# A change to a kernel

A Trainium2 kernel in raw Bass. Each change is traced through the code before it is run; then its result is given, and at the end why.

## The inputs

From the reference program:

~~~python
kernel_name = 'mk_adj_ffn_d2_adj_r2_33fd1d'
~~~

The reference program's inputs, by name, type and shape:

~~~text
x: float32 [128, 64, 128]
adj: float32 [128, 64, 64]
L0_gnn_weight: float32 [128, 128]
L0_gnn_bias: float32 [128]
L0_ffn_ln1_w: float32 [128]
L0_ffn_ln2_w: float32 [128]
L0_ffn_wq: float32 [128, 128]
L0_ffn_wk: float32 [64, 128]
L0_ffn_wv: float32 [64, 128]
L0_ffn_wo: float32 [128, 128]
L0_ffn_router_w: float32 [8, 128]
L0_ffn_w1: float32 [8, 341, 128]
L0_ffn_w2: float32 [8, 128, 341]
L0_ffn_w3: float32 [8, 341, 128]
L1_gnn_weight: float32 [128, 128]
L1_gnn_bias: float32 [128]
L1_ffn_router_w1: float32 [128, 64]
L1_ffn_router_b1: float32 [64]
L1_ffn_router_w2: float32 [64, 6]
L1_ffn_router_b2: float32 [6]
L1_ffn_expert_w1: float32 [6, 128, 128]
L1_ffn_expert_b1: float32 [6, 128]
L1_ffn_expert_w2: float32 [6, 128, 128]
L1_ffn_expert_b2: float32 [6, 128]
L1_ffn_expert_w3: float32 [6, 128, 128]
L1_ffn_expert_b3: float32 [6, 128]
~~~

## The kernel

This version passes the check below. Parts that the changes do not touch are left out, as marked.

~~~python
from contextlib import ExitStack
import numpy as np
import concourse.bass as bass
from concourse import mybir
P = 128
NB, NN, C = 128, 64, 128
TOK = NB * NN
TG = 4
GT = TG * P
NG = TOK // GT
GR = GT // NN
NH, HD = 4, 32
NE0, HID = 8, 341
HIDP = HID + 1
KC = 3
NE1, RH = 6, 64
R = 2 * P
MB = TOK // R
REG = MB + 1
DUM = NE0 * REG
NBLK = (2 * TOK + NE0 * (R - 1)) // R
NDUM = NE0
ROWS = (DUM + NDUM) * R
# ... lines 24 to 26 left out
LEAD, LOOPED = 16, 60
# ... lines 28 to 49 left out
        self.sem, self.names = sem, names.split()
# ... lines 51 to 58 left out
def build(nc, x, adj_t, gnn0_w, gnn0_b, ln1, ln2, wqkv, wo, router0, w13, w2, gnn1_w, gnn1_b,
          r1_w1, r1_b1, r1_w2, r1_b2, e_w1, e_b1, e_w2, e_b2, e_w3, e_b3, consts, out):
    f32, f32r, bf16 = mybir.dt.float32, mybir.dt.float32r, mybir.dt.bfloat16
    u32, i32 = mybir.dt.uint32, mybir.dt.int32
    ALU, ACT, AX = mybir.AluOpType, mybir.ActivationFunctionType, mybir.AxisListType
    V, S, T, G = nc.vector, nc.scalar, nc.tensor, nc.gpsimd
    SCALE = float(HD) ** -0.5
    slots_in = nc.dram_tensor("slots_in", (ROWS, C), f32, kind="Internal").ap()
# ... lines 67 to 70 left out
    def two_tiles(row):
        return slots_in[bass.ds(row, R), :].rearrange("(t p) c -> p t c", p=P)
    with ExitStack() as whole:
# ... lines 74 to 77 left out
        sb, sem = sb_in(whole), sem_in(whole)
        all_banks = whole.enter_context(nc.psum_tensor("banks", [P, 8 * 512], f32))
        banks = [all_banks[:, i * 512:(i + 1) * 512] for i in range(8)]
        cst = sb("cst", [P, C_N])
        ident = cst[:, C_ID:C_ID + P]
        iota8 = cst[:, C_IOTA:C_IOTA + 8]
        base_all = sb("base_all", [P, NG * TG, C])
        slots_all = sb("slots_all", [P, NG, 2 * TG], u32)
# ... lines 86 to 98 stand in the diff
        with ExitStack() as ctx:
            sb, sem = sb_in(ctx), sem_in(ctx)
            f_all = sb("f_all", [P, NG * TG, C])
            gw, gb, wo_sb = sb("gw", [P, C]), sb("gb", [P, C]), sb("wo_sb", [P, C])
            one_raw, one2, gb2 = sb("one_raw", [NN, P]), sb("one2", [NN, P], f32r), sb("gb2", [NN, P], f32r)
            rw = sb("rw", [P, NE0])
            rws = sb("rws", [P, NE0])
            wq_raw = sb("wq_raw", [P, 576])
            wq_hi, wq_lo = sb("wq_hi", [P, 576], f32r), sb("wq_lo", [P, 576], f32r)
            trib, oneb = sb("trib", [P, P], bf16), sb("oneb", [P, P], bf16)
# ... lines 109 to 127 left out
            sel, carry, carry_b = sb("sel", [P, TG, 8], bf16), sb("carry", [P, 8]), sb("carry_b", [P, 8], bf16)
            carry_f, full = sb("carry_f", [P, 8], bf16), sb("full", [1, 8])
# ... lines 130 to 152 left out
            B_RANK = 7
            B_SC = 1
# ... lines 155 to 160 stand in the diff
                             "rank wh wl")
            router = Steps(sem("router"), "lg top topi topf oh carb sel rk ssum dtop ohr car slotf slot keep")
            def sweep(engine, body):
                for i in range(EVEN):
                    body([i - k if i >= k else None for k in range(DEEP + 1)])
                with engine.Fori(EVEN, NG) as i:
                    body([i - k for k in range(DEEP + 1)])
# ... lines 168 to 174 stand in the diff
                    if isinstance(i, int):
                        g = [n if 0 <= n < NG else None for n in g]
# ... lines 177 to 179 left out
                with engine.Fori(EVEN // 2, NG // 2) as j:
                    for u in range(2):
                        step(j * 2 + u, u)
                for i in range(NG, NG + DEEP):
# ... lines 184 to 201 left out
            with nc.Block() as block:
                @block.sync
                def _(sp):
                    def load_x(g):
                        if has(g - 1):
                            sp.wait_ge(at["st0"], g)
                        sp.dma_start(base_all[:, bass.ds(g * TG, TG), :], x[bass.ds(g * GT, GT), :].rearrange("(t p) c -> p t c", p=P)).then_inc(ld_x, 16)
# ... lines 209 to 229 left out
                    for k in range(NDUM):
                        sp.dma_start(two_tiles((DUM + k) * R), zrow[:, :].unsqueeze(1).broadcast_to([P, 2, C])).then_inc(zero_fill, 16)
                    for e in range(NE0):
                        sp.dma_start(two_tiles(e * REG * R), zrow[:, :].unsqueeze(1).broadcast_to([P, 2, C])).then_inc(zero_fill, 16)
                    with sp.Fori(2, NG - 1) as g:
                        load_adj(g)
                        load_x(g + 1)
                    load_adj(NG - 1)
# ... lines 238 to 243 stand in the diff
                    G.memset(mhalf[:, :, :], -0.5).then_inc(pool_w, 1)
                    G.memset(one_raw[:, :], 0.0).then_inc(pool_w, 1)
                    G.memset(zrow[:, :], 0.0).then_inc(zeroed, 1)
# ... lines 247 to 273 left out
                    def rms(g):
                        if g is not None:
                            pool.wait_ge(at["ssv"], g + 1)
                            if has(g - 1):
                                pool.wait_ge(at["flat"], g)
                                pool.wait_ge(router.sem, router.at("lg", g - 1))
                            G.tensor_tensor(rr2[:, :], ssv[:, :], mhalf[:, 0, :], ALU.pow).then_inc(at["rms"], 1)
                    def sc(n, g, p):
                        if g is not None:
                            if n == 0:
                                if first(g):
                                    pool.wait_ge(zero_fill, 16 * (NDUM + NE0))
                                pool.wait_ge(at["flat"], g + 1)
                                pool.wait_ge(router.sem, router.at("slot", g))
                                G.tensor_tensor(spare2[:, :], mhalf[:, 0, 0:1], mhalf[:, 0, 0:1], ALU.add)
                            G.indirect_dma_start(
                                out=slots_in, out_offset=bass.IndirectOffsetOnAxis(ap=slot_now0[p][:, n:n + 1], axis=0),
                                in_=flat[p][:, n // 2, :], in_offset=None, bounds_check=ROWS - 1).then_inc(scattered[p], 16)
# ... lines 292 to 305 left out
                def _(act):
# ... lines 307 to 338 left out
                    def hi(g):
                        if g is not None:
# ... lines 341 to 343 left out
                            S.activation(hT_hi[:, :], banks[B_HT][:, :], ACT.Copy).then_inc(at["hi"], 1)
                    def vd(g):
                        if g is not None:
# ... lines 347 to 356 left out
                            S.activation(vg[NN:P, :, 1, :, 33:65], vp[NN:P], ACT.Copy).then_inc(at["vd"], 1)
                    def exp(g):
                        if g is not None:
# ... lines 360 to 362 left out
                            S.activation(pr[:, :, :, :], sc[:, :, :, :], ACT.Exp, scale=SCALE).then_inc(at["exp"], 1)
# ... lines 364 to 371 left out
                    def yTc(g):
                        if g is not None:
# ... lines 374 to 376 left out
                            S.activation(yT[:, :, :], banks[B_YT][:, :], ACT.Copy).then_inc(at["yTc"], 1)
# ... lines 378 to 385 left out
                    def flat_(g, p):
                        if g is not None:
                            act.wait_ge(at["rms"], g + 1)
                            if has(g - 2):
                                act.wait_ge(scattered[p], pair(g, p) * (2 * TG) - 16 * 2 * TG)
                            for t in range(TG):
                                last = S.activation(flat[p][:, t, :], f2[:, t, :], ACT.Copy, scale=rr2[:, t:t + 1])
                            last.then_inc(at["flat"], 1)
                    def f2Tc(g):
                        if g is not None:
# ... lines 396 to 398 left out
                            S.activation(f2T[:, :, :], banks[B_F2T][:, :], ACT.Copy).then_inc(at["f2Tc"], 1)
                    def body(g, p, i):
                        vd(g[4])
                        hp_(g[3])
# ... lines 403 to 408 stand in the diff
                        xn_(g[1])
                        prTc(g[4])
# ... lines 411 to 413 left out
                    act.wait_ge(router.sem, router.at("dtop", NG - 1))
                    S.activation(top_all[:, :, :], top_all[:, :, :], ACT.Exp)
                @block.vector
                def _(dve):
                    def weights():
# ... lines 419 to 422 left out
                        V.tensor_scalar(wq_raw[:, :], wq_raw[:, :], ln[:, 0:1], None, ALU.mult).then_inc(dve_w, 1)
                        V.tensor_scalar(rws[:, :], rw[:, :], ln[:, 1:2], None, ALU.mult).then_inc(dve_w, 1)
                        dve.wait_ge(dve_w, 2)
                        V.tensor_tensor(gb2[NN // 2:, :], gb[NN // 2:NN, :], gb2[NN // 2:, :].bitcast(f32), ALU.subtract).then_inc(dve_w, 1)
# ... lines 427 to 429 left out
                        V.tensor_copy(oneb[:, :], cst[:, C_ONE:C_ONE + P]).then_inc(dve_w, 1)
# ... lines 431 to 433 left out
                        V.tensor_tensor(wq_lo[:, :], wq_raw[:, :], wq_hi[:, :].bitcast(f32), ALU.subtract).then_inc(dve_w, 1)
# ... lines 435 to 456 left out
                    def nm0(g):
                        if g is not None:
# ... lines 459 to 461 left out
                            V.scalar_tensor_tensor(nm_a[:, :], mv_a[:, :, 0], -1.0, rs_a[:, :], ALU.mult, ALU.mult).then_inc(at["nm0"], 1)
                    def degc(g):
                        if g is not None:
                            dve.wait_ge(at["deg"], g + 1)
                            V.tensor_scalar(deg_all[:, bass.ds(g * TG, TG)], banks[B_DEG][:, 0:TG * NN].rearrange("p (t e) -> p t e", t=TG)[:, :, 0], 1e-5, None, ALU.add).then_inc(at["degc"], 1)
# ... lines 467 to 500 left out
                    def lo(g):
                        if g is not None:
                            dve.wait_ge(at["hi"], g + 1)
                            V.tensor_tensor(hT_lo[:, :], banks[B_HT][:, :], hT_hi[:, :].bitcast(f32), ALU.subtract).then_inc(at["lo"], 1)
# ... lines 505 to 578 left out
                    def ssv_(g):
                        if g is not None:
# ... lines 581 to 583 left out
                            V.tensor_scalar(ssv[:, :], ss[:, :], 1.0 / C, 1e-6, ALU.mult, ALU.add).then_inc(at["ssv"], 1)
                    def lg_(g):
                        if g is not None:
                            dve.wait_ge(at["rms"], g + 1)
                            dve.wait_ge(at["logits"], g + 1)
                            V.tensor_tensor(lg[:, :, :], banks[B_LOGITS][:, 0:TG * NN].rearrange("p (t e) -> p t e", t=TG)[:, :, 0:8],
                                            rr2[:, :].unsqueeze(2).broadcast_to([P, TG, 8]), ALU.mult).then_inc(router.sem, 1)
# ... lines 591 to 619 left out
                    def carb(g):
                        if g is not None:
# ... lines 622 to 626 left out
                            V.tensor_copy(carry_b[:, :], carry[:, :]).then_inc(router.sem, 1)
# ... lines 628 to 636 left out
                    def dtop_(g):
                        if g is not None:
                            dve.wait_ge(router.sem, router.at("top", g))
                            V.tensor_tensor(top_all[:, bass.ds(g * TG, TG), :], top[:, :, :], top[:, :, 0:1].broadcast_to([P, TG, 8]), ALU.subtract).then_inc(router.sem, 1)
                    def rk(g):
                        if g is not None:
# ... lines 643 to 648 stand in the diff
                            V.tensor_tensor(ohr[:, :, :, :], oh[:, :, :, :], rank[:, :, :].unsqueeze(2).broadcast_to([P, TG, 2, 8]), ALU.mult).then_inc(router.sem, 1)
                    def slotf_(g):
# ... lines 651 to 653 left out
                    def slot(g, p):
                        if g is not None:
                            dve.wait_ge(router.sem, router.at("slotf", g))
                            if has(g - 2):
                                dve.wait_ge(scattered[p], pair(g, p) * (2 * TG) - 16 * 2 * TG)
                            V.tensor_copy(slot_now0[p][:, :], slotf[:, :]).then_inc(router.sem, 1)
                            V.tensor_copy(slots_f[:, bass.ds(g, 1), :].rearrange("p o s -> p (o s)"), slotf[:, :]).then_inc(router.sem, 1)
                    def body(g, p, i):
# ... lines 662 to 686 left out
                        lo(g[2])
                        f2_(g[4])
                        sub(g[3])
                        nm0(g[0])
# ... lines 691 to 696 stand in the diff
                        qs(g[2])
                        qc(g[2])
# ... lines 699 to 703 left out
                    def link(ins):
                        n[0] += 1
                        ins.then_inc(dve_t, 1)
                        dve.wait_ge(dve_t, n[0])
# ... lines 708 to 715 stand in the diff
                    link(V.tensor_copy(nblk[:, :], cnti[:, :]))
                    link(V.tensor_copy(table[:, 0, 0:8], cst[0:1, C_IOTA:C_IOTA + 8]))
                @block.tensor
                def _(pe):
# ... lines 720 to 761 left out
                    def hT(g):
                        if g is not None:
# ... lines 764 to 767 left out
                            elif exists(g - 1):
                                pe.wait_ge(at["hi"], g)
                                pe.wait_ge(at["lo"], g)
# ... lines 771 to 990 left out
                    def rank(g):
                        if g is not None:
# ... lines 993 to 995 left out
                                pe.wait_ge(at["degc"], g + 5)
                            elif exists(g - 1):
# ... lines 998 to 1004 stand in the diff
                                last = T.matmul(bank[:, (t + 1) * 8:TG * 8], oneb[:, :],
                                                sel[:, t:t + 1, :].broadcast_to([P, TG - 1 - t, 8]), start=False, stop=t == TG - 2)
# ... lines 1007 to 1022 left out
                        y(g[4])
                        gnn(g[1])
                        rank(g[5])
# ... lines 1026 to 1040 stand in the diff
            padded, real, gated = sem("padded"), sem("real_slots"), sem("gated")
            xT_done, first_done, rest_done, h_done, y_done = (sem(n) for n in ("pe_xT", "pe_first", "pe_rest", "pe_h", "pe_y"))
            hi_done, silu_done, silu_rest = sem("hi_done"), sem("silu_done"), sem("silu_rest")
            lo_done, prod_done, y_copied = sem("lo_done"), sem("prod_done"), sem("y_copied")
# ... lines 1045 to 1051 left out
            mhalf = sb("mhalf1", [P, NG * TG])
# ... lines 1053 to 1130 left out
            def later(g, n):
                return None if isinstance(g, int) and g < n else g
# ... lines 1133 to 1153 left out
            with nc.Block() as block:
                @block.sync
                def _(sp):
                    row_reg = nc.alloc_register(mybir.EngineType.SP, "row")
                    def row_of(k):
                        sp.reg_load(row_reg, table[0:1, 1, bass.ds(k, 1)])
                        return sp.snap(row_reg, min_val=0, max_val=ROWS - R)
                    exp_reg = nc.alloc_register(mybir.EngineType.SP, "expert")
                    def expert_of(k):
                        sp.reg_load(exp_reg, table[0:1, 0, bass.ds(k, 1)])
                        return sp.snap(exp_reg, min_val=0, max_val=NE0 - 1)
                    def weights_of(e, k, u):
                        if live_prior(k, 4):
                            sp.wait_ge(w_lo_done, k - 3)
# ... lines 1168 to 1189 stand in the diff
                            sp.wait_ge(y_copied, k - 6)
                            sp.dma_start(slots_out[bass.ds((k - 7) * R, R), :].rearrange("(t p) c -> p t c", p=P),
                                         ys[:, (u - 7) % 2, :, :]).then_inc(st[(u - 7) % 2], 16)
                    def lda(g, p):
                        if g is not None:
# ... lines 1195 to 1198 left out
                            src = adj_t[bass.ds(g * GT, GT), :].rearrange("(t b m) n -> b m t n", b=2, m=NN)
# ... lines 1200 to 1211 left out
                    def store(g):
                        if g is not None:
                            sp.wait_ge(at["ob"], g + 1)
                            sp.dma_start(out[bass.ds(g * GT, GT), :].rearrange("(t p) c -> p t c", p=P), ob[:, :, :]).then_inc(stored, 16)
                    def body(g, p):
                        lda(later(g[0], 2), p[0])
# ... lines 1218 to 1220 left out
                    def zero_rows(e):
                        row = sp.value_load(fill[0:1, e:e + 1], min_val=0, max_val=ROWS - R)
# ... lines 1223 to 1231 stand in the diff
                    sweep(sp, body)
                    sp.wait_ge(stored, 16 * NG)
# ... lines 1234 to 1243 stand in the diff
                                G.memset(gate[:, :, :], 0.0).then_inc(zeroed, 1)
                    def weights():
# ... lines 1246 to 1260 left out
                        for low, w, high in ((ew1_lo, ew1, ew1_hi), (rw1_lo, rw1, rw1_hi), (eb3_s, eb3, eb3_hi)):
                            G.tensor_tensor(low[:, :], w[:, :], high[:, :].bitcast(f32), ALU.subtract).then_inc(prepared, 1)
# ... lines 1263 to 1265 left out
                    def gt(n, g, p):
                        if g is not None:
# ... lines 1268 to 1277 left out
                            if isinstance(g, int) and g < 2:
                                pool.wait_ge(y_copied, 20 + n if g == 0 else 40 + n if n < 4 else LOOPED - 4 + n)
                            G.indirect_dma_start(out=rows[p][:, n, :], out_offset=None, in_=slots_out[0:filled(g) * R, :],
                                                 in_offset=bass.IndirectOffsetOnAxis(ap=slot_now[p][:, n:n + 1], axis=0),
                                                 bounds_check=filled(g) * R - 1).then_inc(gathered[p], 16)
# ... lines 1283 to 1300 left out
                    def body(g, p):
# ... lines 1302 to 1309 left out
                        rstd0(None if isinstance(g[1], int) and g[1] == 1 else g[1])
# ... lines 1311 to 1315 left out
                    weights()
                    sweep(pool, body)
# ... lines 1318 to 1326 stand in the diff
                            act.wait_ge(h_done, k - 1)
# ... lines 1328 to 1335 stand in the diff
                                act.wait_ge(h_done, k - 1)
                            S.activation(xT_hi[:, u % 2, :], banks[0][:, 0:R], ACT.Copy, scale=ln[:, 1:2]).then_inc(hi_done, 1)
                        if live(k, 1):
                            par = (u - 1) % 2
                            act.wait_ge(first_done, k)
                            if live_prior(k, 3):
                                act.wait_ge(prod_done, k - 2)
                            S.activation(act1[:, par, 0:2, :].rearrange("p c r -> p (c r)"), banks[1 + 3 * par][:, :], ACT.Silu).then_inc(silu_done, 1)
                            act.wait_ge(rest_done, k)
                            S.activation(act1[0:widths[2], par, 2, :], banks[2 + 3 * par][0:widths[2], 0:R], ACT.Silu).then_inc(silu_rest, 1)
                        if live(k + 1, 0):
                            weight_hi(k + 1, (u + 1) % 4)
                    def ra(n, g):
                        if g is not None:
                            act.wait_ge(per["a"].sem, per["a"].at(f"a{n}", g))
                            reused(act, "b", n, g)
                            S.activation(h1[n % 3][:, :], banks[B_A[n]][:, :], ACT.Relu, bias=eb1[:, n:n + 1]).then_inc(per["ra"].sem, 1)
                    def rb(n, g):
                        if g is not None:
                            act.wait_ge(per["b"].sem, per["b"].at(f"b{n}", g))
                            reused(act, "m", n, g)
                            S.activation(h2[n % 3][:, :], banks[B_B[n]][:, :], ACT.Relu, bias=eb2[:, n:n + 1]).then_inc(per["rb"].sem, 1)
                    def tT_(g):
                        if g is not None:
# ... lines 1360 to 1362 left out
                            S.activation(tT[:, :, :], banks[B_AT][:, :], ACT.Copy).then_inc(at["tT"], 1)
                    def hi(g, p):
                        if g is not None:
# ... lines 1366 to 1368 left out
                            S.activation(f3_hi[p][:, :], banks[B_F3T][:, :], ACT.Copy).then_inc(at["hi"], 1)
                    def rhr(g):
                        if g is not None:
# ... lines 1372 to 1374 left out
                            S.activation(rhT[:, :], banks[B_RH][0:RH, :], ACT.Relu, bias=rb1[:, :]).then_inc(at["rhr"], 1)
                    def etop_(g):
                        if g is not None:
# ... lines 1378 to 1380 left out
                            S.activation(etop[:, :, :], dtop[:, :, :], ACT.Exp).then_inc(at["etop"], 1)
                    def ep_(g):
                        if g is not None:
# ... lines 1384 to 1386 left out
                            S.activation(ep[:, :], dp[:, :], ACT.Exp).then_inc(at["ep"], 1)
                    def gTc(g, p):
                        if g is not None:
# ... lines 1390 to 1394 left out
                            S.activation(gateS[p][:, :], banks[B_GATET][0:24, :], ACT.Copy).then_inc(at["gTc"], 1)
# ... lines 1396 to 1427 left out
                def _(dve):
                    made = [0]
                    def link(ins):
                        made[0] += 1
                        ins.then_inc(tabled, 1)
                        dve.wait_ge(tabled, made[0])
# ... lines 1434 to 1476 left out
                    def block_of(k, u):
                        if live(k, 3):
                            dve.wait_ge(y_done, k - 2)
                            if live_prior(k, 5):
                                dve.wait_ge(st[(u - 3) % 2], half(k - 5, u - 5))
                            if isinstance(k, int) and k == 4:
                                table_of_blocks(4)
                            V.tensor_copy(ys[:, (u - 3) % 2, :, :].rearrange("p t c -> p (t c)"), banks[7][:, 0:2 * C]).then_inc(y_copied, 1)
                        if live(k, 0):
                            dve.wait_ge(hi_done, k + 1)
                            if live_prior(k, 2):
                                dve.wait_ge(h_done, k - 1)
                            if isinstance(k, int) and 0 <= k - AHEAD < TG:
                                t = k - AHEAD
                                if t < TG - 1:
                                    dve.wait_ge(tile_aT, t + 1)
                                else:
                                    dve.wait_ge(at["aT"], 1)
                                V.tensor_copy(tT[:, t, :], banks[0][:, R:R + P]).then_inc(tile_tT if t < TG - 1 else at["tT"], 1)
                            if isinstance(k, int) and 0 <= k - AHEAD - 1 < TG:
# ... lines 1497 to 1504 stand in the diff
                            if live_prior(k, 3):
                                dve.wait_ge(y_done, k - 2)
                            V.tensor_tensor(prod[0:widths[2], par, 2, :], banks[2 + 3 * par][0:widths[2], R:2 * R], act1[0:widths[2], par, 2, :], ALU.mult)
                            dve.wait_ge(silu_done, k)
                            dve.wait_ge(h_done, k)
                            V.tensor_tensor(prod[:, par, 0:2, :].rearrange("p c r -> p (c r)"), banks[3 + 3 * par][:, :],
                                            act1[:, par, 0:2, :].rearrange("p c r -> p (c r)"), ALU.mult).then_inc(prod_done, 1)
                    NS = NG * 2 * TG
# ... lines 1513 to 1515 left out
                    blk_i, at_row = gate_bc[1][:, 4, 3 * NS:4 * NS].bitcast(i32), gate_bc[1][:, 5, 0:NS]
                    slots = slots_f[:, :, :].rearrange("p g s -> p (g s)")
                    def real_slots(step):
                        if step == 0:
                            V.tensor_tensor(lt, slots.unsqueeze(2).broadcast_to([P, NS, 8]),
                                            cst[:, C_BASE + 1:C_BASE + 9].unsqueeze(1).broadcast_to([P, NS, 8]), ALU.is_ge).then_inc(real, 1)
# ... lines 1522 to 1528 left out
                        elif step == 3:
                            V.tensor_copy(blk, blk_i).then_inc(real, 1)
                            dve.wait_ge(real, 5)
                            V.scalar_tensor_tensor(col, blk, -float(R), slots, ALU.mult, ALU.add).then_inc(real, 1)
                            V.scalar_tensor_tensor(at_row, e_of, -float(REG), blk, ALU.mult, ALU.add).then_inc(real, 1)
# ... lines 1534 to 1542 left out
                        else:
                            dve.wait_ge(real, 10)
                            V.scalar_tensor_tensor(slots_all[:, :, :].rearrange("p g s -> p (g s)"), e_of, float(R), col, ALU.mult, ALU.add).then_inc(real, 1)
                    def held(n):
                        V.memset(spare2[:, n:n + 1], 0.0)
                    def pick(g, p):
                        if g is not None:
# ... lines 1550 to 1552 left out
                            V.tensor_copy(gate_now[p][:, :], gates_all[:, bass.ds(g, 1), :].rearrange("p o s -> p (o s)")).then_inc(at["pick"], 1)
# ... lines 1554 to 1635 left out
                    def lo(g, p):
                        if g is not None:
                            dve.wait_ge(at["hi"], g + 1)
                            if has(g - 2):
                                dve.wait_ge(per["a"].sem, per["a"].at("a5", g - 2))
                            V.tensor_tensor(f3_lo[p][:, :], banks[B_F3T][:, :], f3_hi[p][:, :].bitcast(f32), ALU.subtract).then_inc(at["lo"], 1)
# ... lines 1642 to 1693 left out
                    def pk_(g):
                        if g is not None:
                            dve.wait_ge(router.sem, router.at("zr", g))
                            V.tensor_tensor(pk[:, :, :], etop[:, :, 0:2], zr[:, :].unsqueeze(2).broadcast_to([P, TG, 2]), ALU.mult).then_inc(router.sem, 1)
                    def dp_(g):
                        if g is not None:
# ... lines 1700 to 1702 left out
                            V.tensor_tensor(dp[:, :], pk[:, :, 1], pk[:, :, 0], ALU.subtract).then_inc(router.sem, 1)
# ... lines 1704 to 1711 left out
                    def rk1(g):
                        if g is not None:
                            dve.wait_ge(router.sem, router.at("rk0", g))
                            V.tensor_tensor(rk[:, :, 1], ep[:, :], rk[:, :, 0], ALU.mult).then_inc(router.sem, 1)
                    def ohr_(g):
                        if g is not None:
                            dve.wait_ge(router.sem, router.at("rk1", g))
                            V.tensor_tensor(ohr[:, :, :, :], oh[:, :, :, :], rk[:, :, :].unsqueeze(3).broadcast_to([P, TG, 2, 8]), ALU.mult).then_inc(router.sem, 1)
# ... lines 1720 to 1730 left out
                    def glo_(g):
                        if g is not None:
                            dve.wait_ge(router.sem, router.at("ghi", g))
                            V.tensor_tensor(gate[:, :, 8:16].bitcast(f32r), gate[:, :, 24:32], gate[:, :, 0:8], ALU.subtract).then_inc(router.sem, 1)
                    def ob_(g):
                        if g is not None:
# ... lines 1737 to 1739 left out
                            V.tensor_tensor(ob[:, :, :], banks[B_OT][:, :].rearrange("p (t c) -> p t c", t=TG), base_all[:, bass.ds(g * TG, TG), :],
                                            ALU.add).then_inc(at["ob"], 1)
                    def body(g, p):
                        pick(later(g[0], 2), p[0])
                        var1(later(g[2], 1))
                        add0(later(g[1], 2), p[1])
# ... lines 1746 to 1752 stand in the diff
                        m(0, g[3], p[3])
                        m(1, g[3], p[3])
                        scale(later(g[1], 1), p[1])
# ... lines 1756 to 1759 left out
                        xn_(later(g[1], 1))
# ... lines 1761 to 1780 left out
                    def gates_of_all(step):
# ... lines 1782 to 1785 left out
                        elif step == 1:
                            dve.wait_ge(gated, 2)
                            V.scalar_tensor_tensor(two, total, 1e-9, two, ALU.mult, ALU.add).then_inc(gated, 1)
                            dve.wait_ge(gated, 3)
                            V.reciprocal(share, two).then_inc(gated, 1)
                        else:
                            dve.wait_ge(gated, 4)
                            V.tensor_tensor(gates_all[:, :, :].rearrange("p g (t k) -> p (g t) k", k=2), top_all[:, :, 0:2],
                                            share.unsqueeze(2).broadcast_to([P, NG * TG, 2]), ALU.mult).then_inc(gated, 1)
                    def ahead(k):
# ... lines 1796 to 1816 left out
                        elif k == LOOPED + 2:
# ... lines 1818 to 1820 left out
                        elif k == LOOPED + 3:
                            scale(0, 0)
                        elif k == LOOPED + 4:
                            xn_(0)
                        elif k == LOOPED + 9:
                            add0(1, 1)
                        elif k == LOOPED + 10:
                            st1(0)
                            mv1(0)
# ... lines 1830 to 1837 stand in the diff
                    def block_and_ahead(k, u):
                        block_of(k, u)
                        if isinstance(k, int):
# ... lines 1841 to 1845 left out
                def _(pe):
                    experts = [nc.alloc_register(mybir.EngineType.PE, f"expert{u}") for u in range(4)]
                    def expert(u):
                        return pe.snap(experts[u], min_val=0, max_val=NE0 - 1)
                    def first_group(t):
# ... lines 1851 to 1858 left out
                        if 0 <= t < TG:
                            T.matmul(banks[0][:, R:R + P], xn[:, t, :], adjt[0][:, t, :], start=True, stop=True).then_inc(tile_aT if t < TG - 1 else at["aT"], 1)
                        if 1 <= t <= TG:
                            T.matmul(banks[0][:, R + P:R + 2 * P], tT[:, t - 1, :], gw[:, :], start=True, stop=True).then_inc(tile_gnn if t < TG else at["gnn"], 1)
# ... lines 1863 to 1868 left out
                    def block_of(k, u):
                        if live(k, 0):
                            pe.wait_ge(ld[u], quarter(k, u))
                            if live_prior(k, 1):
                                pe.wait_ge(lo_done, k)
                            if isinstance(k, int):
                                first_group(k - AHEAD)
                            for t in range(2):
                                last = T.transpose(banks[0][:, t * P:(t + 1) * P], xs[:, u, t, :], ident)
                            last.then_inc(xT_done, 1)
                        if live(k, 1):
                            par = (u - 1) % 2
                            pe.wait_ge(lo_done, k)
                            pe.wait_ge(w_lo_done, k)
                            if live_prior(k, 3):
                                pe.wait_ge(prod_done, k - 2)
                            hidden(par, 1 + 3 * par, 0, 0, 0)
                            hidden(par, 1 + 3 * par, 1, 0, 1).then_inc(first_done, 1)
                            hidden(par, 2 + 3 * par, 0, 0, 2)
                            hidden(par, 2 + 3 * par, 1, 1, 2).then_inc(rest_done, 1)
                            hidden(par, 3 + 3 * par, 0, 1, 0)
                            hidden(par, 3 + 3 * par, 1, 1, 1).then_inc(h_done, 1)
                        if live(k, 2):
                            e, par = expert((u - 2) % 4), u % 2
                            pe.wait_ge(prod_done, k - 1)
                            if live_prior(k, 3):
                                pe.wait_ge(y_copied, k - 2)
                            if isinstance(k, int) and k == 3:
                                pe.wait_ge(tabled, TABLE)
                                for n in range(2):
                                    T.matmul(banks[7][0:1, R + n * NBLK:R + (n + 1) * NBLK], entry[:, n, 0:1], ident[:, 0:NBLK], start=True, stop=True)
                            for t in range(2):
                                for c in range(KC):
                                    last = T.matmul(banks[7][:, t * P:(t + 1) * P], prod[0:widths[c], par, c, t * P:(t + 1) * P],
                                                    w2_sb[0:widths[c], bass.ds(e * (KC * C) + c * C, C)], start=c == 0, stop=c == KC - 1)
                            last.then_inc(y_done, 1)
                        if live(k, 0):
                            if isinstance(k, int) and k == NE0:
                                pe.wait_ge(tabled, TABLE + 2)
                            pe.reg_load(experts[u], table[0:1, 0, bass.ds(k, 1)])
                    def fill_up(n):
                        for k in range(n):
                            T.matmul(banks[3][:, 0:2 * P], ident, cst[:, 0:2 * P], start=True, stop=True)
# ... lines 1912 to 1938 left out
                    def rh(g, p):
                        if g is not None:
                            if FIRST_F3 == "rh":
                                pe.wait_ge(at["lo"], g + 1)
                            for q, (ww, ff) in enumerate(((rw1_hi, f3_hi), (rw1_hi, f3_lo), (rw1_lo, f3_hi))):
                                last = T.matmul(banks[B_RH][0:RH, :], ww[:, :], ff[p][:, :], start=q == 0, stop=q == 2)
                            last.then_inc(at["rh"], 1)
# ... lines 1946 to 1951 stand in the diff
                                last = T.matmul(banks[B_LOGITS][:, t * 8:t * 8 + 8], rhT[:, t * P:(t + 1) * P], rw2[:, :], start=True, stop=True)
                            last.then_inc(at["logits"], 1)
# ... lines 1954 to 1961 left out
                    def a(n, g, p):
                        if g is not None:
                            if FIRST_F3 == f"a{n}":
                                pe.wait_ge(at["lo"], g + 1)
# ... lines 1966 to 2022 left out
                    def body(g, p):
# ... lines 2024 to 2037 left out
                        f3T(later(g[0], 1))
# ... lines 2039 to 2045 left out
                        b(5, g[1])
                        c(0, g[1])
# ... lines 2048 to 2059 stand in the diff
    half = HD // 2
    def swapped(w):
        return w.reshape(-1, 2, half, C)[:, ::-1].reshape(-1, C)
# ... lines 2063 to 2065 left out
    w13 = np.zeros((C, NE0, 2, HIDP), np.float32)
    w13[:, :, 0, :HID] = a["L0_ffn_w1"].transpose(2, 0, 1)
    w13[:, :, 1, :HID] = a["L0_ffn_w3"].transpose(2, 0, 1)
    w2 = np.zeros((NE0, KC * P, C), np.float32)
# ... lines 2070 to 2098 left out
~~~

## The check

Each version is built for the chip and then run in the instruction-level simulator with its race detector on. The run must end, and the outputs must be finite and agree with the reference within bounds. A version can fail by a data race, a semaphore race, a deadlock, NaN or inf, wrong values, a read of memory that it has not written, or a refusal by the build. The simulator fills memory that was never written with NaN and refuses most reads of bytes that still belong to an earlier tile.

## Change 1, to the kernel above

~~~diff
--- before.py
+++ after.py
@@ -86,13 +86,16 @@
         gates_all = sb("gates_all", [P, NG, 2 * TG])
         w_raw, ld_wr = sb("w_raw", [P, 4, 2 * HIDP]), [sem(f"ld_expert{u}") for u in range(4)]
         ln = sb("ln", [P, 2])
+        w_hi, w_lo = sb("w_hi", [P, 2, 2 * HIDP], f32r), sb("w_lo", [P, 2, 2 * HIDP], f32r)
+        w_hi_done, w_lo_done = sem("w_hi_done"), sem("w_lo_done")
         w2_sb = sb("w2_sb", [P, NE0 * KC * C])
         deg_all = sb("deg_all", [P, NG * TG])
-        table, due = sb("table", [1, 2, NBLK], i32), sb("due", [1, 8], i32)
+        table, due = sb("table", [1, 2, NBLK], i32), sb("due", [1, 2, 8], i32)
+        due_at = [[], []]
         top_all = sb("top_all", [P, NG * TG, 8])
         flat = [sb(f"flat{i}", [P, TG, C]) for i in range(2)]
         zrow, slot_now0 = sb("zrow", [P, C]), [sb(f"slot_now{i}", [P, 2 * TG], u32) for i in range(2)]
-        zero_fill, zero_fill2 = sem("zero_fill"), sem("zero_fill2")
+        zero_fill, early_due = sem("zero_fill"), sem("early_due")
         scattered = [sem(f"scattered{i}") for i in range(2)]
         fill = sb("fill", [1, 8], i32)
         slots_f, nblk = sb("slots_f", [P, NG, 2 * TG]), sb("nblk", [P, 8])
@@ -155,6 +158,8 @@
             DEEP = 5
             EVEN = 8
             LAST_STEP = "keep"
+            EARLY = NG - 3
+            due_groups = ((EARLY + 1) // 2, EARLY // 2)
             at = signals(sem, "st0 mv0 var0 rstd0 nm0 xn deg degc gnnT tT gnn x1 st1 mv1 var1 rstd1 nmr hp f "
                              "hT hi lo pq pqs pk pks qc qs kc ks qr kr v vd "
                              "scores max sub exp prT prTc y rden yn yT yTc wo f2 base ssq ssv rms flat f2T f2Tc logits "
@@ -168,7 +173,7 @@
                 for i in range(NG, NG + DEEP):
                     body([i - k if i - k < NG else None for k in range(DEEP + 1)])
             def but_last(g):
-                return None if isinstance(g, int) and g == NG - 1 else g
+                return None if isinstance(g, int) and g >= NG - 2 else g
             def sweep2(engine, body):
                 def step(i, u):
                     g = [i - k for k in range(DEEP + 1)]
@@ -238,6 +243,10 @@
                     for e in range(4):
                         sp.dma_start(w_raw[:, e, :], w13[:, e * 2 * HIDP:(e + 1) * 2 * HIDP]).then_inc(ld_wr[e], 16)
                     sp.wait_ge(ld_w2, 16)
+                    sp.wait_ge(early_due, 3)
+                    for p, groups in enumerate(due_groups):
+                        for k in range(NE0):
+                            due_at[p].append(sp.value_load(due[0:1, p, k:k + 1], min_val=16 * 2 * TG * groups, max_val=16 * TG * NG))
                 @block.gpsimd
                 def _(pool):
                     G.memset(adjt[:, :, :], 0.0).then_inc(zeroed, 1)
@@ -403,6 +412,9 @@
                         yTc(g[5])
                         hi(g[3])
                         f_(g[3])
+                        if isinstance(g[5], int) and g[5] == NG - 1:
+                            act.wait_ge(ld_wr[0], 16)
+                            S.activation(w_hi[:, 0, :], w_raw[:, 0, :], ACT.Copy).then_inc(w_hi_done, 1)
                         ssq(g[5])
                         f2Tc(g[5])
                         exp(g[4])
@@ -643,6 +655,12 @@
                             dve.wait_ge(at["rank"], g + 1)
                             V.tensor_tensor(rank[:, :, :], banks[B_RANK][:, 0:TG * 8].rearrange("p (t e) -> p t e", t=TG),
                                             cst[:, C_BASE:C_BASE + 8].unsqueeze(1).broadcast_to([P, TG, 8]), ALU.add).then_inc(router.sem, 1)
+                            if isinstance(g, int) and g == EARLY:
+                                V.tensor_scalar(full[:, :], banks[B_RANK][0:1, 64:72], float(R), -1.0, ALU.is_ge, ALU.mult).then_inc(early_due, 1)
+                                dve.wait_ge(early_due, 1)
+                                for p, groups in enumerate(due_groups):
+                                    V.tensor_scalar(due[:, p, :], full[:, :], 16.0 * 2 * TG * (NG // 2 - groups), 16.0 * TG * NG,
+                                                    ALU.mult, ALU.add).then_inc(early_due, 1)
                     def ohr_(g):
                         if g is not None:
                             dve.wait_ge(router.sem, router.at("rk", g))
@@ -691,6 +709,9 @@
                         if first(g[0]):
                             weights()
                         st1(g[1])
+                        if isinstance(g[4], int) and g[4] == NG - 1:
+                            dve.wait_ge(w_hi_done, 1)
+                            V.tensor_tensor(w_lo[:, 0, :], w_raw[:, 0, :], w_hi[:, 0, :].bitcast(f32), ALU.subtract).then_inc(w_lo_done, 1)
                         ssv_(g[4])
                         ks(g[2])
                         mv1(g[1])
@@ -708,8 +729,6 @@
                     dve.wait_ge(router.sem, router.at(LAST_STEP, NG - 1))
                     link(V.tensor_copy(carry_f[:, :], carry[:, :]))
                     dve.wait_ge(pe_t, 1)
-                    link(V.tensor_scalar(full[:, :], banks[0][0:1, 8:16], float(R), -16.0 * 2 * TG, ALU.is_ge, ALU.mult))
-                    link(V.tensor_scalar(due[:, :], full[:, :], 16.0 * TG * NG, None, ALU.add))
                     link(V.scalar_tensor_tensor(fill[:, :], banks[0][0:1, 0:8], float(R), cst[0:1, C_BASE:C_BASE + 8], ALU.max, ALU.add))
                     link(V.tensor_scalar(cnti[:, :], banks[0][:, 0:8], 1.0, float(R - 1), ALU.max, ALU.add))
                     link(V.tensor_scalar(cnti[:, :], cnti[:, :], 8, None, ALU.arith_shift_right))
@@ -998,7 +1017,11 @@
                                 pe.wait_ge(router.sem, router.at("rk", g - 1))
                             pe.wait_ge(router.sem, router.at("sel", g))
                             pe.wait_ge(router.sem, router.at("carb", g))
+                            if isinstance(g, int) and g == EARLY + 1:
+                                pe.wait_ge(early_due, 1)
                             bank = banks[B_RANK]
+                            if isinstance(g, int) and g == EARLY:
+                                T.matmul(bank[:, 64:72], oneb[:, :], carry_b[:, :], start=True, stop=True)
                             T.matmul(bank[:, 0:TG * 8], trib[:, :], sel[:, :, :].rearrange("p t e -> p (t e)"), start=True, stop=False)
                             T.matmul(bank[:, 0:TG * 8], oneb[:, :], carry_b[:, :].unsqueeze(1).broadcast_to([P, TG, 8]), start=False, stop=False)
                             for t in range(TG - 1):
@@ -1026,15 +1049,12 @@
                     pe.wait_ge(ld_w, 16 * 8)
                     sweep(pe, body)
                     pe.wait_ge(dve_t, 1)
-                    T.matmul(banks[0][:, 8:16], oneb[:, :], carry_b[:, :], start=True, stop=True)
                     T.matmul(banks[0][:, 0:8], oneb[:, :], carry_f[:, :], start=True, stop=True).then_inc(pe_t, 1)
         with ExitStack() as ctx:
             sb, sem = sb_in(ctx), sem_in(ctx)
             xs, ys = sb("xs", [P, 4, 2, C]), sb("ys", [P, 2, 2, C])
             widths = (P, P, HIDP - 2 * P)
             xT_hi, xT_lo = sb("xT_hi", [P, 2, R], f32r), sb("xT_lo", [P, 2, R], f32r)
-            w_hi, w_lo = sb("w_hi", [P, 2, 2 * HIDP], f32r), sb("w_lo", [P, 2, 2 * HIDP], f32r)
-            w_hi_done, w_lo_done = sem("w_hi_done"), sem("w_lo_done")
             act1, prod = sb("act1", [P, 2, KC, R]), sb("prod", [P, 2, KC, R])
             ld = [sem(f"ld_slots{u}") for u in range(4)]
             st = [sem(f"st_slots{j}") for j in range(2)]
@@ -1168,22 +1188,20 @@
                             sp.dma_start(w_raw[:, u, :], w13[:, bass.ds(e * (2 * HIDP), 2 * HIDP)]).then_inc(ld_wr[u], 16)
                     def block_of(k, u):
                         if live(k, 0):
-                            if isinstance(k, int) and k == 0:
-                                sp.wait_ge(scattered[0], 16 * TG * NG)
                             if isinstance(k, int) and k < NE0:
-                                value = sp.value_load(due[0:1, k:k + 1], min_val=16 * 2 * TG * (NG // 2 - 1), max_val=16 * TG * NG)
                                 row = k * REG * R
                             else:
                                 if isinstance(k, int) and k == NE0:
                                     sp.wait_ge(tabled, TABLE + 2)
-                                    sp.wait_ge(zero_fill, 16 * (NDUM + NE0 + NE0 // 2))
-                                    sp.wait_ge(zero_fill2, 16 * (NE0 // 2))
-                                    sp.wait_ge(scattered[1], 16 * TG * NG)
+                                    sp.wait_ge(zero_fill, 16 * (NDUM + NE0 + NE0))
+                                    for p in range(2):
+                                        sp.wait_ge(scattered[p], 16 * TG * NG)
                                 row = row_of(k)
                             if live_prior(k, 4):
                                 sp.wait_ge(xT_done, k - 3)
                             if isinstance(k, int) and k < NE0:
-                                sp.wait_ge(scattered[1], value)
+                                for p in range(2):
+                                    sp.wait_ge(scattered[p], due_at[p][k])
                             sp.dma_start(xs[:, u, :, :], slots_in[bass.ds(row, R), :].rearrange("(t p) c -> p t c", p=P)).then_inc(ld[u], 16)
                             weights_of(k if isinstance(k, int) and k < NE0 else expert_of(k), k, u)
                         if live(k, 7):
@@ -1223,9 +1241,9 @@
                         sp.dma_start(two_tiles(row), zrow[:, :].unsqueeze(1).broadcast_to([P, 2, C])).then_inc(zero_fill, 16)
                     def block_and_adj(k, u):
                         block_of(k, u)
-                        if isinstance(k, int) and k in (3, 5):
-                            zero_rows(k - 3)
-                            zero_rows(k - 2)
+                        if isinstance(k, int) and 3 <= k < 6:
+                            for e in ((0, 1, 2, 3), (4, 5), (6, 7))[k - 3]:
+                                zero_rows(e)
                         if isinstance(k, int) and LOOPED < k <= LOOPED + 2:
                             lda(k - LOOPED - 1, k - LOOPED - 1)
                     blocks(sp, block_and_adj, 7)
@@ -1234,10 +1252,13 @@
                 @block.gpsimd
                 def _(pool):
                     def last_group():
-                        for n in range(2 * TG):
+                        for m in range(4 * TG):
+                            p, n = m // (2 * TG), m % (2 * TG)
                             G.indirect_dma_start(
-                                out=slots_in, out_offset=bass.IndirectOffsetOnAxis(ap=slot_now0[1][:, n:n + 1], axis=0),
-                                in_=flat[1][:, n // 2, :], in_offset=None, bounds_check=ROWS - 1).then_inc(scattered[1], 16)
+                                out=slots_in, out_offset=bass.IndirectOffsetOnAxis(ap=slot_now0[p][:, n:n + 1], axis=0),
+                                in_=flat[p][:, n // 2, :], in_offset=None, bounds_check=ROWS - 1).then_inc(scattered[p], 16)
+                            if p == 0:
+                                continue
                             if n in (1, 3):
                                 G.memset(adjt[n // 2][:, :, :], 0.0).then_inc(zeroed, 1)
                             elif n == 5:
@@ -1318,9 +1339,6 @@
                 @block.scalar
                 def _(act):
                     S.preload_act_table(ACT.Silu)
-                    for e in range(NE0 // 2, NE0):
-                        row = act.value_load(fill[0:1, e:e + 1], min_val=0, max_val=ROWS - R)
-                        act.dma_start(two_tiles(row), zrow[:, :].unsqueeze(1).broadcast_to([P, 2, C])).then_inc(zero_fill2, 16)
                     def weight_hi(k, u):
                         act.wait_ge(ld_wr[u], quarter(k, u))
                         if live_prior(k, 2):
@@ -1328,8 +1346,6 @@
                             act.wait_ge(w_lo_done, k - 1)
                         S.activation(w_hi[:, u % 2, :], w_raw[:, u, :], ACT.Copy).then_inc(w_hi_done, 1)
                     def block_of(k, u):
-                        if isinstance(k, int) and k == 0:
-                            weight_hi(0, 0)
                         if live(k, 0):
                             act.wait_ge(xT_done, k + 1)
                             if live_prior(k, 2):
@@ -1497,8 +1513,9 @@
                                 x3_tile(k - AHEAD - 1)
                             V.scalar_tensor_tensor(xT_lo[:, u % 2, :], banks[0][:, 0:R], ln[:, 1:2], xT_hi[:, u % 2, :].bitcast(f32),
                                                    ALU.mult, ALU.subtract).then_inc(lo_done, 1)
-                            dve.wait_ge(w_hi_done, k + 1)
-                            V.tensor_tensor(w_lo[:, u % 2, :], w_raw[:, u, :], w_hi[:, u % 2, :].bitcast(f32), ALU.subtract).then_inc(w_lo_done, 1)
+                            if not isinstance(k, int) or k > 0:
+                                dve.wait_ge(w_hi_done, k + 1)
+                                V.tensor_tensor(w_lo[:, u % 2, :], w_raw[:, u, :], w_hi[:, u % 2, :].bitcast(f32), ALU.subtract).then_inc(w_lo_done, 1)
                         if live(k, 1):
                             par = (u - 1) % 2
                             dve.wait_ge(silu_rest, k)
@@ -1746,7 +1763,7 @@
                         f3_(later(g[2], 1))
                         add1(later(g[1], 2), p[1])
                         ob_(g[4])
-                        lo(g[2], p[2])
+                        lo(later(g[2], 1), p[2])
                         st0(later(g[1], 2))
                         mv0(later(g[1], 2))
                         var0(later(g[1], 2))
@@ -1830,8 +1847,10 @@
                             var1(0)
                         elif k == LOOPED + 11:
                             f3_(0)
+                        elif k == LOOPED + 12:
+                            lo(0, 0)
                             add1(1, 1)
-                        elif k == LOOPED + 12:
+                        elif k == LOOPED + 13:
                             st0(1)
                             mv0(1)
                             var0(1)
@@ -1946,6 +1965,8 @@
                     def logits(g):
                         if g is not None:
                             pe.wait_ge(at["rhr"], g + 1)
+                            if isinstance(g, int) and g == 0:
+                                pe.wait_ge(y_copied, NBLK)
                             if exists(g - 1):
                                 pe.wait_ge(per["ra"].sem, per["ra"].at("ra5", g - 1))
                             for t in range(TG):
@@ -2048,12 +2069,11 @@
                         a(1, g[0], p[0])
                         a(0, g[0], p[0])
                     def block_and_first(k, u):
-                        block_of(k, u)
                         if isinstance(k, int) and k == NBLK + 1:
                             f3T(0)
-                    fill_up(8)
+                        block_of(k, u)
+                    fill_up(3)
                     blocks(pe, block_and_first, 2)
-                    fill_up(2)
                     sweep(pe, body)
 def laid_out(inp):
     a = {k: np.ascontiguousarray(v) for k, v in inp.items()}
~~~

### Trace

1. The hunks, in order.
 - Allocations: `w_hi`, `w_lo` and their semaphores move to the outer scope. `due` becomes [1,2,8], `due_at` is a Python list, and `early_due` replaces `zero_fill2`.
 - `EARLY = NG - 3`, `due_groups`; `but_last` now drops two groups.
 - SP, first block: waits `early_due` 3, then 16 value loads.
 - ACT and DVE, first block: expert 0's `w_hi`/`w_lo`.
 - DVE `rk`: `full`, `due` from bank 7 columns 64:72. The tail links and the old bank 0 matmul go.
 - PE `rank`: one extra matmul and one extra wait.
 - SP `block_of`: waits on both parities; zero rows regrouped onto SP.
 - Pool `last_group`: 16 scatters. ACT: its zero DMAs and `weight_hi(0, 0)` go.
 - DVE: `w_lo` for k=0 is skipped; `lo(0, 0)` moves to `ahead(LOOPED + 12)`, `st0(1)` to +13.
 - PE: `logits(0)` waits `y_copied`; `f3T(0)` precedes `block_of`; `fill_up` counts change.

2. Constants. TOK=8192, GT=512, NG=16, R=256, EARLY=13, `due_groups` = (7, 6). NBLK = (16384+2040)//256 = 71.

3. Are the due values right? At `rank(13)`, `carry_b` counts groups 0..12: even groups 0..12 are 7, odd groups 1..11 are 6. Each group adds 16*8=128. With full = -1, due[0] = -128*(8-7)+1024 = 896 and due[1] = -128*2+1024 = 768. With full = 0, both are 1024, the grand total. The minima 896 and 768 match `min_val`.

4. Can a later DMA's increments meet the 896 or 768 wait? The Trainium skill's DMA page warns that two DMAs in flight on one semaphore can fill a partial count. `flat_(14)` waits `scattered[0]` at 8*128-128 = 896 before `at["flat"]` rises, and group 14 is scattered only after that. `flat_(13)` waits 768 on `scattered[1]`, and group 13 follows. Each threshold is reached before the next group is issued, so no foreign increment can meet it.

5. Deferred groups. `but_last` drops 14 and 15. Group 14 sits in `flat[0]` and `slot_now0[0]`, group 15 in the other pair. No group 16 overwrites either. Both buffers are in the outer scope, and `last_group` issues m=0..7 from p=0, then 8..15 from p=1. Totals reach 1024 on each. Whether an omitted line aliases `flat[0]` in the second scope is not visible.

6. Bank 7 at g=13. The new matmul writes columns 64:72 with start=True, then the main group starts with start=True. The PSUM page says the start clears bits, not data, so 64:72 survives. DVE reads after `at["rank"]` 14, which follows in PE order. The extra DVE read comes after the `rk` increment: can PE write bank 7 under it? `rank(14)` waits `early_due` 1, signalled by that read. `deg` also uses this bank by the `degc` wait of g+5, yet deg's last group is 15 and g+4=17 lies past it. Printed writers are covered.

7. `full` and `due`. `early_due` goes to 1 with `full`, DVE waits for 1 before reading it, and two writes take it to 3. SP waits 3 before reading `due`. All increments come from one engine. Both operations are on partition 0, and the output is int32 with exact values. With the tail's old reads of `full` gone, `due` has no other writer.

8. First-block weight split. ACT at g[5]=15 waits `ld_wr[0]` 16; SP issues that load before its `early_due` wait. DVE waits `w_hi_done` 1 at g[4]=15, which is nominally step 19 against ACT's step 20. Is that a cycle? The next DVE call, `ssv_(g[4])`, already consumes the result of ACT's `ssq(g[5])` for the same group 15, and the new ACT line stands just before `ssq`. DVE's `f2_(15)` is earlier than the wait. ACT needs nothing more from DVE than before, so the wait is met.

9. Counts in the second block. `w_hi_done` and `w_lo_done` enter at 1. For k=1 DVE waits `w_hi_done` 2, supplied by `weight_hi(1)` from ACT's k=0 trip. PE at k=1 waits `w_lo_done` 1, already true for expert 0. SP at k=4 waits `w_lo_done` 1 before refilling slot 0, after both readers. Counts agree.

10. Zero rows. SP issues 4 at k=3, 2 at k=4, 2 at k=5, all experts once. `zero_fill` ends at 16*24=384, the value waited at k=8, along with both 1024 totals. Their rows start at max(count,256) in a region, clear of first blocks and of scattered rows. SP's first eight reads wait both parities by `due_at[p][k]`. The early scatters themselves waited for the initial fill.

11. Tail, `f3T(0)` at k=72. PE now waits for `f3_(0)` before `block_of(72)`. DVE does `f3_(0)` at k=71, after prod of block 70, and needs y of block 68, done at PE k=70. No dependence on PE k=72 is visible. The hidden banks of block 70 have been read by then.

12. `lo(0, 0)` at DVE k=72 waits `hi`, hence ACT, hence `f3T(0)`. DVE's copy of block 69 (`y_copied` 70) comes before it in the same trip, and PE's y of block 70 needs only 70. Could ACT's `hi(0)` sit behind work on group 1? `lo(0)` used to precede `xn_(1)` in DVE's body, so ACT's `hi(0)` cannot follow `tT_(1)`. The moved `add1(1, 1)` and `st0(1)` feed no printed ACT call. No cycle is seen.

13. Bank 7 afterwards. `lo(0)` formerly implied that block 70 was copied; now the copy is at k=73, later. `logits(0)` waits `y_copied` 71, given at k=73, whose `y_done` 71 comes from PE k=72. DVE runs to k=73 for live(k,3), so LOOPED+13 executes. The values of `B_RH` and `B_A` are left out, so another bank 7 writer ahead of logits cannot be checked.

14. Build. `w_hi` and `w_lo` add 2*5472 = 10944 bytes to the first scope, whose total cannot be formed. SP keeps 16 loaded values across blocks; no limit is stated.

15. Weighing. The riskiest new accesses are the extra bank 7 read, closed by `pe.wait_ge(early_due, 1)`, and block 70's copy after `lo(0)`, closed for logits by `pe.wait_ge(y_copied, NBLK)`. No printed line fails; the remaining doubts are an omitted bank assignment, registers and space. The forecast is a pass.

Verdict before the run: it passes the check (chance of passing: 77 in 100).

### Result

The version passed the check.

## Why change 1 passed

A near version failed with a data race:

~~~text
PsumBankConflict: PSUM bank conflict (core 0): PE WRITE(banks) and the earlier DVE READ(banks) both use PSUM bank 7, partitions 0-31, and nothing orders them: the earlier instruction is DVE instruction #1529 and engine PE is only synchronized with DVE instructions through #1524.
Prior Instruction I-7402 : DVE TensorCopy wait:S[st_slots0]>=560 out=[dt.float32@ys_set:[[512, 128], [1, 256]]] in=[dt.float32@banks_set+3584:[[4096, 128], [1, 256]]]  update:S[y_copied]++1
[cut]
~~~

From that version to this one:

~~~diff
--- before.py
+++ after.py
@@ -1242,7 +1242,7 @@
                     def block_and_adj(k, u):
                         block_of(k, u)
-                        if isinstance(k, int) and 4 <= k < 8:
-                            zero_rows(2 * k - 8)
-                            zero_rows(2 * k - 7)
+                        if isinstance(k, int) and 3 <= k < 6:
+                            for e in ((0, 1, 2, 3), (4, 5), (6, 7))[k - 3]:
+                                zero_rows(e)
                         if isinstance(k, int) and LOOPED < k <= LOOPED + 2:
                             lda(k - LOOPED - 1, k - LOOPED - 1)
@@ -1966,4 +1966,6 @@
                         if g is not None:
                             pe.wait_ge(at["rhr"], g + 1)
+                            if isinstance(g, int) and g == 0:
+                                pe.wait_ge(y_copied, NBLK)
                             if exists(g - 1):
                                 pe.wait_ge(per["ra"].sem, per["ra"].at("ra5", g - 1))
~~~

The easiest place to break is PSUM bank 7 where the block phase hands over to the sweep. The change runs `lo(0, 0)` at `k == LOOPED + 12` = 72. DVE copies block 70 out of `banks[7][:, 0:2 * C]` one trip later, at k = 73. PE can therefore get through `lo`, `rh` and `rhr` while that copy is pending. In the kernel before the change, `lo(0)` ran in DVE's sweep body, after all the block copies, so waiting on it covered the copy.

The near version's message names this read: offset 3584 = 7 × 512, `y_copied` updated, `st_slots0` >= 560. Since 560 = 16 × 35, it follows the store of block 68, so it is block 70's copy. PE was synchronized only through #1524, and the read is #1529. The PE write is not named; likely it is the first matmul of `logits(0)`.

This version adds `pe.wait_ge(y_copied, NBLK)` there. NBLK = 71, and block 70's copy makes the 71st increment. The `zero_rows` regrouping touches neither bank 7 nor `y_copied`.

The deciding rule, from the message, is that PE's write and DVE's read of one bank and quadrant must be ordered. The Trainium skill's PSUM page says the same for the chip, where such a collision raises an error and can corrupt data. The near version on a chip: not run.

The trace in hindsight. The forecast was right. Step 13 decided it: it saw that `lo(0)` no longer covers block 70's copy at k = 73, and closed it with the wait for 71. The recounts agree: due values 896 and 768, `zero_fill` 384, `w_hi` plus `w_lo` 10944 bytes. 

Several steps rested on left-out lines: 8 on the waits of `ssq` and `ssv_`, 6 on the bank of `deg`, 11 and 12 on the waits of `f3T` and ACT's `hi`, 13 on the sweep's bank assignments. The pass settles, for the simulator, the doubts about `flat[0]` aliasing, an unordered bank 7 writer ahead of `logits`, the w_hi cycle, space, and SP's 16 loaded values. The near message bears out step 13's choice of risk.

To carry over. When a handoff step such as `lo(0, 0)` moves ahead of the last PSUM copy on its engine, check that each later PE write to that bank stands behind a wait that covers the copy, because waits on the moved step no longer cover it.
